# Two layers of multi-head attention and routed experts, causal attention between

A Trainium2 kernel in raw Bass, and a series of changes to it. Each change is traced through the code, then its result is given.

In each layer `stage_heads` runs two rounds over eight groups of four heads: the tensor engine writes scores to PSUM banks 2 to 5, the scalar engine takes their exponentials, and the value sums gather in bank 6. Banks 0, 1 and 7 form a ring that carries the scores for row maxima, the transposed maxima (`mT`), the transposed heads (`oT`, `OT`) and the output projection (`wo`); a prologue of `PRO` = 33 entries comes before rounds of `PER` = 148. The tensor engine counts filled entries in `ring_full`; the scalar engine reads only `mT` entries and counts them in `maxT_ready`, and the vector engine reads all others and counts them in `ring_read`, and `fill` waits on one of these two before it overwrites a bank. The expert stage then gathers token tiles through six buffers, with the GpSimd engine issuing the indirect DMAs. After layer 0 `stage_attention` runs causal attention over four sequences, with the banks handed over through the `a_` semaphores.

## The inputs

The reference program's inputs, by name, type and shape:

~~~text
L0_attn_x: float32 [4, 512, 128]
L0_attn_Wq: float32 [128, 128]
L0_attn_Wk: float32 [128, 128]
L0_attn_Wv: float32 [128, 128]
L0_ffn_ln1_g: float32 [128]
L0_ffn_ln1_b: float32 [128]
L0_ffn_ln2_g: float32 [128]
L0_ffn_ln2_b: float32 [128]
L0_ffn_wq: float32 [128, 128]
L0_ffn_bq: float32 [128]
L0_ffn_wk: float32 [128, 128]
L0_ffn_bk: float32 [128]
L0_ffn_wv: float32 [128, 128]
L0_ffn_bv: float32 [128]
L0_ffn_wo: float32 [128, 128]
L0_ffn_bo: float32 [128]
L0_ffn_gate_w: float32 [128, 8]
L0_ffn_gate_b: float32 [8]
L0_ffn_w1: float32 [8, 128, 512]
L0_ffn_b1: float32 [8, 512]
L0_ffn_w2: float32 [8, 512, 128]
L0_ffn_b2: float32 [8, 128]
~~~

## The kernel

This version passes the check below. Parts that the changes do not touch are left out, as marked.

~~~python
from contextlib import ExitStack
import numpy as np
import concourse.bass as bass
from concourse import mybir
F32 = mybir.dt.float32
BF16 = mybir.dt.bfloat16
I32 = mybir.dt.int32
U32 = mybir.dt.uint32
ALU = mybir.AluOpType
ACT = mybir.ActivationFunctionType
AX = mybir.AxisListType
P = 128
B, T = 4, 512
TT = T // P
NT = B * TT
NH, HD = 16, 8
E, F = 8, 512
FC = F // P
EPS = 1e-5
GROUP = 4
GROUPS = NH // GROUP
PARTS = 3
Q_PART = (0, 0, 0, 1, 1, 2)
K_PART = (0, 1, 2, 0, 1, 0)
RUNS = ((0, 3), (3, 2), (5, 1))
STACK = len(Q_PART) * HD
SROWS = 2 * STACK
VW = HD + 1
TILES = NT + E - 1
TILES += TILES % 2
LDQK = 4
STORED = 2 * len(RUNS) * 16
_AT, _W = {}, 0
for _name, _n in (("ident", P), ("wq", P), ("wk", P), ("wv", P), ("wo", P), ("aq", P), ("ak", P), ("av", P),
                  ("bv", P), ("bo", P), ("causal", P), ("before", P), ("ones", P), ("gate_w", E), ("gate_b", E),
                  ("g1", 1), ("b1", 1), ("g2", 1), ("b2", 1), ("bq", 1), ("bk", 1), ("iota", E), ("tile", TILES),
                  ("place", P), ("back", NT), ("row", 1), ("slot", TILES)):
    _AT[_name] = (_W, _W + _n)
    _W += _n
PARAMS = _W
DEEP = 6
SUMS = (2, 7)
BEHIND = 3
EW = F + FC * P + FC + P
PREP_ORDER = ((("x", 0), ("x", 1), ("u", 0), ("x", 2), ("u", 1), ("x", 3), ("u", 2), ("u", 3)),
              (("x", 0), ("u", 0), ("x", 1), ("u", 1), ("x", 2), ("x", 3), ("u", 2), ("u", 3)))
NEXT = {(2, 2): 0, (3, 0): 1, (3, 2): 2, (3, 3): 3, (4, 2): 4}
PREPARED = len(NEXT)
def stat_number(layer, rows, b):
    n = layer * 4 * B + 1
    if rows in ("x", "u"):
        return n + PREP_ORDER[layer].index((rows, b))
    return n + {"ffn": 2, "attn": 3}[rows] * B + b
class Tally:
    def __init__(self, sem):
        self.sem, self.n, self.base, self.per = sem, 0, None, 0
    def add(self, ins, by=1):
        ins.then_inc(self.sem, by)
        self.n += by
        return ins
    def now(self):
        return self.n if self.base is None else self.base + self.n
    def enter(self, i, per):
        self.base, self.per, self.start = i * per, per, self.n
    def leave(self, rounds):
        assert self.n - self.start == self.per, (self.n - self.start, self.per)
        self.n = self.start + rounds * self.per
        self.base = None
def ring_entries():
    order, late = {}, 0
    def put(*key):
        order[key] = len(order)
    for k in range(2 * GROUPS):
        for u in range(8):
            if not at_end(k, u):
                for y in range(2):
                    put("max", *lookahead(k, u, y))
            if u == 3:
                put("mT", k + 1)
            if u == 4 and k:
                put("oT", k - 1)
            if u == 7 and k == GROUPS:
                put("OT", 0)
            if u == 0 and k == GROUPS + 1:
                put("wo", 0)
    for what in TAIL:
        if what == "max":
            put("max", *lookahead(k, LATE[late // 2], late % 2))
            late += 1
        elif what == "oT":
            put("oT", k)
        elif what in ("OT", "wo"):
            put(what, 1)
    return order
def lookahead(k, u, y):
    e = 2 * u + y
    return k + 2, e // TT, e % TT
LATE = (6, 7)
TAIL = ("values", "max", "values", "max", "oT", "max", "OT", "max", "wo")
def at_end(k, u):
    return k == 2 * GROUPS - 1 and u in LATE
RING = ring_entries()
PER = len(RING)
RING_BANKS = (0, 1, 7)
PRO = 16 + 1 + 16
ORDER = list(RING)
DVE_READ = {key: sum(o[0] != "mT" for o in ORDER[:r + 1]) for key, r in RING.items()}
DPER = PER - 2 * GROUPS
DPRO = PRO - 1
def program(nc, x, params, experts, out):
    with ExitStack() as ctx:
        def sb(name, shape, dt=F32):
            return ctx.enter_context(nc.sbuf_tensor(name, shape, dt))
        def sem(name):
            return ctx.enter_context(nc.semaphore(name))
        q_dram = nc.dram_tensor("q_stacks", (B, NH, STACK, T), BF16).ap()
        k_dram = nc.dram_tensor("k_stacks", (B, NH, STACK, T), BF16).ap()
        n_dram = nc.dram_tensor("expert_in", (NT * P, P), F32).ap()
        y_dram = nc.dram_tensor("expert_out", ((NT + TILES) * P, P), F32).ap()
        par = sb("par", [P, PARAMS])
        X = sb("X", [P, NT, P])
        U = sb("U", [P, NT, P])
        N = sb("N", [P, NT, P])
        Nb = sb("Nb", [P, 2, TT, P])
        Y = sb("Y", [P, NT, P])
# ... lines 126 to 137 left out
        M = sb("M", [P, 2, TT, GROUP])
# ... lines 139 to 141 left out
        MT = sb("MT", [PARTS * GROUP, 2, T], BF16)
# ... lines 143 to 145 left out
        O = sb("O", [P, TT, P])
        OT = sb("OT", [P, T])
# ... lines 148 to 154 left out
        L = sb("L", [P, NT, E])
# ... lines 156 to 177 left out
        W = [flat[:, i * EW:(i + 1) * EW] for i in range(DEEP)]
# ... lines 179 to 185 left out
        PS = ctx.enter_context(nc.psum_tensor("PS", [P, 8, T], F32))
        def pr(name, rows=P):
            a, b = _AT[name]
            return par[0:rows, a:b]
        S = {n: sem(n) for n in (
# ... lines 191 to 203 left out
        def link(eng, tally, ins):
            tally.add(ins)
            eng.wait_ge(tally.sem, tally.now())
        def ring_bank(n):
            return RING_BANKS[n % 3]
        block = ctx.enter_context(nc.Block())
        @block.sync
        def _(sp):
            def load_x(b):
                sp.dma_start(X[:, b * TT:(b + 1) * TT, :],
                             x[b * T:(b + 1) * T, :].rearrange("(t p) d -> p t d", p=P)).then_inc(S[f"x_loaded{b}"], 16)
# ... lines 215 to 222 left out
            def load_stacks(i, b):
                for r in range(2):
                    for src, to in ((q_dram, Qs[i][r * STACK:(r + 1) * STACK, r::2, :]), (k_dram, Ks[i][r * STACK:(r + 1) * STACK, :, :])):
                        v = src[bass.ds(b, 1), :, :, :].rearrange("o (s r) m t -> m s (o r) t", r=2)[:, :, r, :]
                        sp.dma_start(to, v).then_inc(S[f"qk_loaded{i}"], 16)
                sp.dma_start(Vs[i][:, :, :, :].rearrange("p c h w -> p (c h w)"),
                             Vall[:, bass.ds(b, 1), :].rearrange("p o w -> p (o w)")).then_inc(S[f"v_loaded{i}"], 16)
            def load_max(n, buf, i, h0):
                sp.wait_ge(S["maxT_ready"], n)
                for p in range(PARTS):
                    sp.dma_start(Qs[i][SROWS + p:SROWS + p + 1, h0:h0 + GROUP, :],
                                 MT[p * GROUP:(p + 1) * GROUP, buf, :]).then_inc(S["max_loaded"], 16)
            def load_weights(j, i, through=None):
                e = sp.value_load(owni[0:1, bass.ds(j, 1)], min_val=0, max_val=E - 1)
                if through is not None:
                    sp.wait_ge(S["y_ready"], through)
                sp.dma_start(W[i], experts[bass.ds(e, 1), :, :].rearrange("o p w -> p (o w)")).then_inc(S[f"w_loaded{i}"], 16)
            for layer in range(2):
                for b in range(B):
# ... lines 242 to 253 left out
                    if b == 0:
# ... lines 255 to 258 left out
                        else:
                            sp.wait_ge(S["ring_full"], layer * (PRO + 2 * PER))
                        load_stacks(0, 0)
                for i in range(2):
# ... lines 263 to 301 left out
        def _(pool):
# ... lines 303 to 306 left out
            def inverse_deviations(layer, rows, b, shifted=False):
                t = slice(b * TT, (b + 1) * TT)
                n = stat_number(layer, rows, b)
                pool.wait_ge(S["stat_done"], n)
                if shifted:
                    step.add(nc.gpsimd.tensor_scalar(shift[:, t], mv[:, t, 0], -1.0, None, ALU.mult))
# ... lines 313 to 318 left out
            def last_part(layer, b):
                n = layer * B + b
                pool.wait_ge(S["mids_ready"], 2 * n + 2)
                nc.gpsimd.tensor_tensor(parts[:, b % 2, 1, 2, :], rest[:, b % 2, 1, :], parts[:, b % 2, 1, 1, :],
                                        ALU.subtract).then_inc(S["k_parts"], 1)
            def split_max(buf, ring_read):
                m, part = M[:, buf, :, :], Mp[:, buf, :, :, :]
                pool.wait_ge(S["ring_read"], ring_read)
                link(pool, step, nc.gpsimd.tensor_tensor(part[:, :, 0, :], m, zero[:, :, :], ALU.add))
                link(pool, step, nc.gpsimd.tensor_tensor(Mr[:, :, :], m, part[:, :, 0, :], ALU.subtract))
                link(pool, step, nc.gpsimd.tensor_tensor(part[:, :, 1, :], Mr[:, :, :], zero[:, :, :], ALU.add))
                nc.gpsimd.tensor_tensor(part[:, :, 2, :], Mr[:, :, :], part[:, :, 1, :], ALU.subtract).then_inc(S["max_split"], 1)
            def freed(layer, j):
                pool.wait_ge(S[f"y_stored{j % DEEP}"], 16 * (TILES // DEEP * layer + j // DEEP + 1))
                pool.sem_inc(S["yt_free"], 1)
            for layer in range(2):
                for rows, b in PREP_ORDER[layer]:
# ... lines 336 to 341 left out
                if layer == 0:
                    nc.gpsimd.memset(Qs[1][:, :, :].bitcast(F32), 0.0).then_inc(S["q_clear"], 1)
                with pool.Fori(0, 2) as it:
                    step.enter(it, 2 * GROUPS * 3)
                    for k in range(2 * GROUPS):
                        n_read = DVE_READ[("max",) + lookahead(k - 1, 7, 1)] if k else 0
                        split_max((k + 1) % 2, it * DPER + (read0 + DPRO + n_read))
                step.leave(2)
                for b in range(B):
                    inverse_deviations(layer, "ffn", b)
                pool.wait_ge(S["tokens_ready"], layer + 1)
                pool.wait_ge(S["n_stored"], 16 * B * (layer + 1))
                def fetch(j):
                    k = j % TILES
                    nc.gpsimd.indirect_dma_start(xt[:, j % DEEP, :], None, n_dram,
                                                 bass.IndirectOffsetOnAxis(tok_in[:, k:k + 1], 0)).then_inc(S[f"xt_loaded{j % DEEP}"], 16)
                for j in range(DEEP):
                    fetch(j)
                for j in range(TILES):
                    if j + DEEP <= TILES:
                        pool.wait_ge(S["xt_full"], layer * (TILES + 1) + j + 1)
                        fetch(j + DEEP)
                    pool.wait_ge(S["y_ready"], 2 + layer * TILES + j + 1)
                    nc.gpsimd.indirect_dma_start(y_dram, bass.IndirectOffsetOnAxis(tok_out[:, j:j + 1], 0),
                                                 yt[:, j % DEEP, :], None).then_inc(S[f"y_stored{j % DEEP}"], 16)
                    if j >= BEHIND:
                        freed(layer, j - BEHIND)
                for j in range(TILES - BEHIND, TILES):
                    freed(layer, j)
                if layer == 0:
                    for b in range(B):
                        inverse_deviations(layer, "attn", b)
        @block.tensor
        def _(pe):
# ... lines 376 to 398 left out
            def max_scores(slot_, i, h, c):
                return mm(PS[:, slot_, :], Qs[i][0:SROWS, h, c * P:(c + 1) * P], Ks[i][0:SROWS, h // 2, :],
                          start=True, stop=True)
            def max_columns(slot_, buf):
                bank = PS[0:PARTS * GROUP, slot_, :].bitcast(BF16)
                for c in range(TT):
                    last = nc.tensor.transpose(bank[:, c * P:(c + 1) * P],
                                               Mp[:, buf, c, :, :].rearrange("p a j -> p (a j)"), identb[:, :])
                return last
            def first_maxima(layer):
                read0 = layer * (DPRO + 2 * DPER)
                pe.wait_ge(S["qk_loaded0"], layer * 3 * 16 * LDQK + 16 * LDQK)
                for e in range(16):
                    if e >= 3:
                        pe.wait_ge(S["ring_read"], read0 + e - 2)
                    max_scores(ring_bank(e), 0, e // TT, e % TT).then_inc(S["ring_full"], 1)
            def second_maxima(layer):
                read0, splits = layer * (DPRO + 2 * DPER), layer * (1 + 2 * 2 * GROUPS)
                pe.wait_ge(S["ring_read"], read0 + 14)
                pe.wait_ge(S["max_split"], splits + 1)
                max_columns(ring_bank(16), 0).then_inc(S["ring_full"], 1)
                for e in range(16):
                    if e == 2:
                        pe.wait_ge(S["maxT_ready"], splits + 1)
                    else:
                        pe.wait_ge(S["ring_read"], read0 + 15 + e if e < 2 else read0 + 14 + e)
                    max_scores(ring_bank(17 + e), 0, GROUP + e // TT, e % TT).then_inc(S["ring_full"], 1)
            def stage_heads(layer):
                start = layer * (PRO + 2 * PER)
                splits = layer * (1 + 2 * 2 * GROUPS)
                read0 = layer * (DPRO + 2 * DPER)
                if layer == 0:
                    pe.wait_ge(S["k_ones"], 32)
                pe.wait_ge(S["rests_ready"], 2 * B * (layer + 1))
                pe.wait_ge(S["v_read"], B * (layer + 1))
                with pe.Fori(0, 2) as it:
                    def fill(key):
                        r = RING[key]
                        before = ORDER[r - 3]
                        if r >= 3 and before[0] == "mT":
                            pe.wait_ge(S["maxT_ready"], it * (2 * GROUPS) + (splits + 1 + before[1]))
                        else:
                            n = DVE_READ[before] if r >= 3 else 0
                            pe.wait_ge(S["ring_read"], it * DPER + (read0 + DPRO + n))
                        return ring_bank(PRO + r)
                    def max_pass(k, h, c):
                        kk = k % (2 * GROUPS)
                        s = fill(("max", k, h, c))
                        max_scores(s, kk // GROUPS, (kk % GROUPS) * GROUP + h, c).then_inc(S["ring_full"], 1)
                    def values(k, kc):
                        i, half, y = k // GROUPS, kc // 2, kc % 2
                        w = it * (8 * 2 * GROUPS) + (layer * 32 * 2 * GROUPS // 2 + 8 * k + 4 * half + 4 + 2)
                        pe.wait_ge(S["exp_done"], w)
                        for j in range(GROUP):
                            h = (k % GROUPS) * GROUP + j
                            last = mm(PS[32 * j:32 * j + VW, 6, :], Vs[i][:, kc, h, :],
                                      Pb[:, 4 * half + j, y, :], start=(kc == 0), stop=(kc == TT - 1))
                        if y == 1:
                            last.then_inc(S["pv_done"], 1)
                    def head_rows(k):
                        s = fill(("oT", k))
                        pe.wait_ge(S["o_read"], it * (2 * GROUPS) + (layer * 4 * GROUPS + k + 1))
                        for c in range(TT):
                            last = nc.tensor.transpose(PS[:, s, c * P:(c + 1) * P], oS[:, k % 2, c * P:(c + 1) * P], ident)
                        last.then_inc(S["ring_full"], 1)
                    def outputs_T(i):
                        s = fill(("OT", i))
                        pe.wait_ge(S["ring_read"], it * DPER + (read0 + DPRO + DVE_READ["oT", GROUPS * (i + 1) - 1]))
                        for c in range(TT):
                            last = nc.tensor.transpose(PS[:, s, c * P:(c + 1) * P], O[:, c, :], ident)
                        last.then_inc(S["ring_full"], 1)
                    def project(i):
                        s = fill(("wo", i))
                        pe.wait_ge(S["ring_read"], it * DPER + (read0 + DPRO + DVE_READ["OT", i]))
                        for c in range(TT):
                            last = mm(PS[:, s, c * P:(c + 1) * P], OT[:, c * P:(c + 1) * P], pr("wo"), start=True, stop=True)
                        last.then_inc(S["ring_full"], 1)
                    for k in range(2 * GROUPS):
# ... lines 477 to 480 left out
                        for u in range(8):
# ... lines 482 to 484 left out
                            for y in range(2):
                                kc = 2 * half + y
                                last = mm(PS[:, 2 + 2 * (u % 2) + y, :], Ks[i][0:SROWS + PARTS, h // 2, kc * P:(kc + 1) * P],
                                          Qs[i][0:SROWS + PARTS, h, :], start=True, stop=True)
                            last.then_inc(S["scores_full"], 1)
                            if not at_end(k, u):
                                if u == 0 and (k + 2) % GROUPS == 0:
                                    nxt = (k + 2) // GROUPS % 2
                                    pe.wait_ge(S[f"qk_loaded{nxt}"],
                                               it * (16 * LDQK) + 16 * LDQK * (layer * (3 - nxt) + 1 + (1 - nxt)))
                                for y in range(2):
                                    max_pass(*lookahead(k, u, y))
                            if u in (0, 2) and k:
                                values(k - 1, 2 + u // 2)
                            if u == 3:
                                s = fill(("mT", k + 1))
                                pe.wait_ge(S["max_split"], it * (2 * GROUPS) + (splits + 2 + k))
                                max_columns(s, (k + 1) % 2).then_inc(S["ring_full"], 1)
                            if u == 4 and k:
                                head_rows(k - 1)
                            if u in (5, 7):
                                values(k, u // 7)
                            if u == 7 and k == GROUPS:
                                outputs_T(0)
                            if u == 0 and k == GROUPS + 1:
                                project(0)
                    late = [lookahead(k, u, y) for u in LATE for y in range(2)]
                    chunks = [2, 3]
                    for what in TAIL:
                        if what == "values":
                            values(k, chunks.pop(0))
                        elif what == "max":
                            max_pass(*late.pop(0))
                        elif what == "oT":
                            head_rows(k)
                        elif what == "OT":
                            outputs_T(1)
                        else:
                            project(1)
            def logits(layer, b):
                pe.wait_ge(S["hT2_ready"], layer * B + b + 1)
                if b >= 2:
                    pe.wait_ge(S["logits_read"], layer * B + b - 1)
                for c in range(TT):
                    last = mm(PS[:, 4 + b % 2, c * E:(c + 1) * E], hT2[:, b, c * P:(c + 1) * P], pr("gate_w"), start=True, stop=True)
                last.then_inc(S["logits_full"], 1)
# ... lines 531 to 549 left out
            def stage_experts(layer):
                done, rounds = layer * TILES, TILES // DEEP
                turns = layer * (TILES + 1)
                def turn(i, n):
                    pe.wait_ge(S[f"xt_loaded{i}"], n)
                    nc.tensor.transpose(PS[:, i % 2, 0:P], xt[:, i, :], ident).then_inc(S["xt_full"], 1)
                turn(0, 16 * (layer * (rounds + 1) + 1))
                with pe.Fori(0, rounds) as it:
                    def result(i):
                        pe.wait_ge(S["y_ready"], it * DEEP + (done + i + 1))
                        pe.wait_ge(S["mid_ready"], it * DEEP + (done + i + 1))
                        for c in range(FC):
                            last = mm(PS[:, 4 + i % 2, 0:P], mid[i % 2][:, c, :], W[i][:, F + c * P:F + (c + 1) * P],
                                      start=(c == 0), stop=(c == FC - 1))
                        last.then_inc(S["y_full"], 1)
# ... lines 565 to 578 left out
            def stage_attention():
                def front(b, c):
                    hb = hT[:, b % 2, :]
                    if c == 0:
                        pe.wait_ge(S["a_rows"], b + 1)
                        if b:
                            pe.wait_ge(S["a_qk_read"], 2 * b)
                        for t in range(TT):
                            last = nc.tensor.transpose(PS[:, 0, t * P:(t + 1) * P], Nb[:, b % 2, t, :], ident)
                        last.then_inc(S["a_hT_filled"], 1)
                    elif c == 1:
                        pe.wait_ge(S["a_hT_ready"], b + 1)
                        if b:
                            pe.wait_ge(S["a_v_read"], b)
                        mm(PS[:, 1, :], pr("aq"), hb, start=True, stop=True).then_inc(S["a_qkv_full"], 1)
                    elif c == 2:
                        mm(PS[:, 0, :], pr("ak"), hb, start=True, stop=True).then_inc(S["a_qkv_full"], 1)
                    else:
                        pe.wait_ge(S["a_qk_read"], 2 * b + 1)
                        for t in range(TT):
                            last = mm(PS[:, 1, t * P:(t + 1) * P], hb[:, t * P:(t + 1) * P], pr("av"), start=True, stop=True)
                        last.then_inc(S["a_qkv_full"], 1)
                def scores(b, c):
                    w, n = (c + 1) * P, b * TT + c
                    if c == 0:
                        pe.wait_ge(S["a_qk_read"], 2 * (b + 1))
                    if n >= 2:
                        pe.wait_ge(S["a_exp"], n - 1)
                    mm(PS[:, 3 + c % 2, 0:w], AT_q[b % 2][:, c * P:w], AT_k[b % 2][:, 0:w],
                       start=True, stop=True).then_inc(S["a_s_full"], 1)
                def turned_read(b, c):
                    if c == TT - 1:
                        pe.wait_ge(S["a_pT3_read"], b + 1)
                    else:
                        pe.wait_ge(S["a_pT_read"], (TT - 1) * b + c + 1)
                def turn(b, c):
                    pe.wait_ge(S["a_exp"], b * TT + c + 1)
                    if b * TT + c >= 2:
                        turned_read((b * TT + c - 2) // TT, (c - 2) % TT)
                    for kc in range(c + 1):
                        last = nc.tensor.transpose(PS[:, 5 + c % 2, kc * P:(kc + 1) * P], AT_p[b % 2][:, c, kc * P:(kc + 1) * P], ident)
                    last.then_inc(S["a_pT_full"], 1)
                def sums(b, c):
                    turned_read(b, c)
                    if c == 0:
                        pe.wait_ge(S["a_v_read"], b + 1)
                        if b >= 2:
                            pe.wait_ge(S["a_o_read"], b - 1)
                    for kc in range(c + 1):
                        last = mm(PS[:, SUMS[b % 2], c * P:(c + 1) * P], AT_pT[c % 2][:, kc * P:(kc + 1) * P],
                                  AT_v[b][:, kc * P:(kc + 1) * P], start=(kc == 0), stop=(kc == c))
                    if c == TT - 1:
                        last.then_inc(S["a_o_full"], 1)
                for c in range(TT):
                    front(0, c)
# ... lines 634 to 654 left out
        def _(act):
            activation = nc.scalar.activation
            act.wait_ge(S["loaded"], 16)
            activation(amx[:, 0, 0:1], pr("row"), ACT.Exp, scale=-1.0)
            act.wait_ge(S["setup_done"], 1)
            def stage_prep(layer):
                def rows(b):
                    act.wait_ge(S["rstd_ready"], stat_number(layer, "u", b))
                    if b >= 2:
                        act.wait_ge(S["hT_filled"], layer * B + b - 1)
                    for c in range(TT):
                        t = b * TT + c
                        last = activation(Nb[:, b % 2, c, :], U[:, t, :], ACT.Identity, bias=shift[:, t:t + 1], scale=rstd[:, t, :])
                    last.then_inc(S["rows_ready"], 1)
                def turned(b):
                    act.wait_ge(S["hT_filled"], layer * B + b + 1)
                    activation(hT[:, b % 2, :], PS[:, 2, :], ACT.Identity, bias=pr("b1"), scale=pr("g1")).then_inc(S["hT_ready"], 1)
                def firsts(b):
                    n = layer * B + b
                    if n >= 2:
                        act.wait_ge(S[f"parts_stored{b % 2}"], n // 2 * STORED)
                    for j, bias in ((0, "bq"), (1, "bk")):
                        act.wait_ge(S["qkv_filled"], 3 * n + 1 + j)
                        activation(parts[:, b % 2, j, 0, :], PS[:, 3 + j, :], ACT.Identity, bias=pr(bias)).then_inc(S["firsts_ready"], 1)
                def mids(b):
                    for j in range(2):
                        act.wait_ge(S["rests_ready"], 2 * (layer * B + b) + j + 1)
                        activation(parts[:, b % 2, j, 1, :], rest[:, b % 2, j, :], ACT.Copy).then_inc(S["mids_ready"], 1)
                rows(0)
                turned(0)
# ... lines 685 to 688 left out
                    mids(b - 1)
                    if b < B - 1:
                        rows(b + 1)
                    firsts(b)
                mids(B - 1)
            def stage_heads(layer):
                start = layer * (PRO + 2 * PER)
                act.wait_ge(S["ring_full"], start + 17)
                activation(MT[:, 0, :], PS[0:PARTS * GROUP, ring_bank(16), :].bitcast(BF16)[:, 0:T], ACT.Copy).then_inc(S["maxT_ready"], 1)
                with act.Fori(0, 2) as it:
                    def filled(key):
                        act.wait_ge(S["ring_full"], it * PER + (start + PRO + RING[key] + 1))
                        return ring_bank(PRO + RING[key])
                    def read_heads(k):
                        act.wait_ge(S["pv_done"], it * (4 * GROUPS) + (layer * 8 * GROUPS + 2 * k + 2 + 2))
                        activation(oS[:, k % 2, :], PS[:, 6, :], ACT.Copy).then_inc(S["o_read"], 1)
                    for k in range(2 * GROUPS):
                        for u in range(8):
                            half = u // 4
                            act.wait_ge(S["scores_full"], it * (16 * GROUPS) + (layer * 32 * GROUPS + 8 * k + u + 1))
                            if u % 4 == 0:
                                act.wait_ge(S["pv_done"], it * (4 * GROUPS) + (layer * 8 * GROUPS + 2 * k + half + 1))
                            activation(Pb[:, u, :, :], PS[:, 2 + 2 * (u % 2):4 + 2 * (u % 2), :], ACT.Exp,
                                       scale=float(HD) ** -0.5).then_inc(S["exp_done"], 1)
                            if u == 2 and k:
                                read_heads(k - 1)
                            if u == 3:
                                s = filled(("mT", k + 1))
                                activation(MT[:, (k + 1) % 2, :], PS[0:PARTS * GROUP, s, :].bitcast(BF16)[:, 0:T],
                                           ACT.Copy).then_inc(S["maxT_ready"], 1)
                    read_heads(2 * GROUPS - 1)
            def stage_routing(layer):
                for b in range(B):
                    act.wait_ge(S["hT2_filled"], layer * B + b + 1)
                    activation(hT2[:, b, :], PS[:, b, :], ACT.Identity, bias=pr("b2"), scale=pr("g2")).then_inc(S["hT2_ready"], 1)
            def stage_experts(layer):
                with act.Fori(0, TILES // DEEP) as it:
                    for i in range(DEEP):
                        act.wait_ge(S["mid_full"], it * DEEP + (layer * TILES + i + 1))
                        for c in range(FC):
                            last = activation(mid[i % 2][:, c, :], PS[:, 2 + i % 2, c * P:(c + 1) * P], ACT.Relu,
                                              bias=W[i][:, 2 * F + c:2 * F + c + 1])
                        last.then_inc(S["mid_ready"], 1)
            def stage_attention():
                def front(b, c):
                    if c == 0:
                        act.wait_ge(S["a_hT_filled"], b + 1)
                        activation(hT[:, b % 2, :], PS[:, 0, :], ACT.Copy).then_inc(S["a_hT_ready"], 1)
                        return
                    act.wait_ge(S["a_qkv_full"], b * 3 + c)
                    if c == 1:
                        activation(AT_q[b % 2], PS[:, 1, :], ACT.Copy, scale=float(P) ** -0.5).then_inc(S["a_qk_read"], 1)
                    elif c == 2:
                        activation(AT_k[b % 2], PS[:, 0, :], ACT.Copy).then_inc(S["a_qk_read"], 1)
                    else:
                        activation(AT_v[b], PS[:, 1, :], ACT.Copy).then_inc(S["a_v_read"], 1)
                for c in range(TT):
                    front(0, c)
                for s in range(B + 1):
                    for c in range(TT):
                        if s < B:
                            w = (c + 1) * P
                            act.wait_ge(S["a_max"], s * TT + c + 1)
                            activation(AT_p[s % 2][:, c, 0:w], PS[:, 3 + c % 2, 0:w], ACT.Exp, bias=amx[:, s % 2, c:c + 1],
                                       accum_out=asum[:, s, c:c + 1]).then_inc(S["a_exp"], 1)
                        if s and c == TT - 1:
                            act.wait_ge(S["a_pT_full"], (s - 1) * TT + c + 1)
                            activation(AT_pT[c % 2], PS[:, 5 + c % 2, :], ACT.Copy).then_inc(S["a_pT3_read"], 1)
                        if s < B - 1:
                            front(s + 1, c)
            for layer in range(2):
                stage_prep(layer)
                stage_heads(layer)
                stage_routing(layer)
                stage_experts(layer)
                if layer == 0:
                    stage_attention()
        @block.vector
        def _(dve):
# ... lines 768 to 772 left out
            def setup():
                dve.wait_ge(S["loaded"], 16)
                link(dve, step, v.tensor_copy(identb[:, :], pr("ident")))
                for name, n in (("pv_done", 2), ("exp_done", 2), ("y_ready", 2),
                                ("yt_free", DEEP), ("setup_done", 1)):
                    dve.sem_inc(S[name], n)
            def statistics(layer, rows, b, src):
                for t in range(b * TT, (b + 1) * TT):
                    step.add(v.bn_stats(stats[:, t, :], src[:, t, :]))
                dve.wait_ge(step.sem, step.now())
                for t in range(b * TT, (b + 1) * TT):
                    last = v.bn_aggr(mv[:, t, :], stats[:, t, :])
                last.then_inc(S["stat_done"], 1)
            def normalise(layer, rows, b, dst, src):
                dve.wait_ge(S["rstd_ready"], stat_number(layer, rows, b))
                for c in range(TT):
                    t = b * TT + c
                    last = v.tensor_scalar(dst[:, c, :], src[:, t, :], mv[:, t, 0:1], rstd[:, t, :], ALU.subtract, ALU.mult)
                return last
# ... lines 792 to 800 left out
            def stage_prep(layer):
# ... lines 802 to 812 left out
                def thirds(b):
                    n = layer * B + b
                    dve.wait_ge(S["mids_ready"], 2 * n + 1)
                    v.tensor_tensor(parts[:, b % 2, 0, 2, :], rest[:, b % 2, 0, :], parts[:, b % 2, 0, 1, :],
                                    ALU.subtract).then_inc(S["q_parts"], 1)
                for i in range(2 * B):
                    if layer == 0 or i >= PREPARED:
                        prep_statistics(layer, i)
                    if layer == 0 and i == 3:
                        setup()
                if layer == 0:
# ... lines 824 to 830 left out
            def row_max(slot_, buf, h, c):
                v.tensor_reduce(M[:, buf, c, h:h + 1], PS[:, slot_, :], AX.X, ALU.max, negate=True).then_inc(S["ring_read"], 1)
            def first_maxima(layer):
                for e in range(16):
                    dve.wait_ge(S["ring_full"], layer * (PRO + 2 * PER) + e + 1)
                    row_max(ring_bank(e), 0, e // TT, e % TT)
            def second_maxima(layer):
                for e in range(16):
                    dve.wait_ge(S["ring_full"], layer * (PRO + 2 * PER) + 17 + e + 1)
                    row_max(ring_bank(17 + e), 1, e // TT, e % TT)
            def stage_heads(layer):
                start = layer * (PRO + 2 * PER)
                read0 = layer * (DPRO + 2 * DPER)
                with dve.Fori(0, 2) as it:
                    step.enter(it, 2 * GROUPS + 2)
                    def filled(key):
                        dve.wait_ge(S["ring_full"], it * PER + (start + PRO + RING[key] + 1))
                        return ring_bank(PRO + RING[key])
                    def max_pass(k, h, c):
                        row_max(filled(("max", k, h, c)), k % 2, h, c)
                    def normalise_heads(k):
                        s = filled(("oT", k))
                        bank = PS[:, s, :].rearrange("p (c j w) -> p c j w", c=TT, j=GROUP)
                        link(dve, step, v.reciprocal(rden[:, :, :, :], bank[:, :, :, HD:HD + 1]))
                        h0 = (k % GROUPS) * GROUP * HD
                        v.tensor_tensor(O[:, :, h0:h0 + GROUP * HD].rearrange("p c (j d) -> p c j d", d=HD),
                                        bank[:, :, :, 0:HD], rden[:, :, :, :].to_broadcast([P, TT, GROUP, HD]),
                                        ALU.mult).then_inc(S["ring_read"], 1)
                    def outputs_T(i):
                        s = filled(("OT", i))
                        v.tensor_copy(OT[:, :], PS[:, s, :]).then_inc(S["ring_read"], 1)
                    def project(i):
                        s = filled(("wo", i))
                        Ub = U[:, bass.ds((it * 2 + i) * TT, TT), :]
                        bo = pr("bo").unsqueeze(1).to_broadcast([P, TT, P])
                        v.tensor_tensor(tmp[:, :, :], PS[:, s, :].rearrange("p (c d) -> p c d", d=P), bo, ALU.add)\
                            .then_inc(S["ring_read"], 1)
                        dve.wait_ge(S["ring_read"], it * DPER + (read0 + DPRO + DVE_READ["wo", i]))
                        link(dve, step, v.tensor_tensor(Ub, Ub, tmp[:, :, :], ALU.add))
                    for k in range(2 * GROUPS):
                        for u in range(8):
                            if not at_end(k, u):
                                for y in range(2):
                                    max_pass(*lookahead(k, u, y))
                            if u == 4 and k:
                                normalise_heads(k - 1)
                            if u == 7 and k == GROUPS:
                                outputs_T(0)
                            if u == 0 and k == GROUPS + 1:
                                project(0)
                    late = [lookahead(k, u, y) for u in LATE for y in range(2)]
                    for what in TAIL:
                        if what == "max":
# ... lines 884 to 893 left out
                def rows(b):
                    normalise(layer, "ffn", b, N[:, b * TT:(b + 1) * TT, :], U).then_inc(S["n_ready"], 1)
# ... lines 896 to 962 left out
            def stage_experts(layer):
# ... lines 964 to 967 left out
                def turned(i, n):
                    dve.wait_ge(S["xt_full"], n)
                    v.tensor_scalar(xT[i % 2][:, :], PS[:, i % 2, 0:P], pr("g2"), pr("b2"), ALU.mult, ALU.add).then_inc(S["xT_ready"], 1)
                turns = layer * (TILES + 1)
                turned(0, turns + 1)
                with dve.Fori(0, rounds) as it:
                    def result(i):
                        dve.wait_ge(S["yt_free"], it * DEEP + (done + i + 1))
                        dve.wait_ge(S["y_full"], it * DEEP + (done + i + 1))
                        v.tensor_tensor(yt[:, i, :], PS[:, 4 + i % 2, 0:P], W[i][:, 2 * F + FC:EW], ALU.add).then_inc(S["y_ready"], 1)
# ... lines 978 to 982 left out
            def add_half(dst, src):
                return v.scalar_tensor_tensor(dst.rearrange("p t d -> p (t d)"), src.rearrange("p t d -> p (t d)"), 0.5,
                                              dst.rearrange("p t d -> p (t d)"), ALU.mult, ALU.add)
            def finish_ffn(layer, b):
                dve.wait_ge(S[f"y_loaded{b}"], 16 * (layer + 1))
                t = slice(b * TT, (b + 1) * TT)
                add_half(X[:, t, :], Y[:, t, :]).then_inc(S["ffn_done"], 1)
            def stage_attention():
                def updated(b):
                    finish_ffn(0, b)
                    dve.wait_ge(S["ffn_done"], b + 1)
                    statistics(0, "attn", b, X)
                def rows(b):
                    if b >= 2:
                        dve.wait_ge(S["a_hT_filled"], b - 1)
                    normalise(0, "attn", b, Nb[:, b % 2, :, :], X).then_inc(S["a_rows"], 1)
                def maxima(b, c):
                    w = (c + 1) * P
                    dve.wait_ge(S["a_s_full"], b * TT + c + 1)
                    bank = PS[:, 3 + c % 2, :]
                    link(dve, step, v.tensor_tensor(bank[:, w - P:w], bank[:, w - P:w], pr("causal"), ALU.add))
                    v.tensor_reduce(amx[:, b % 2, c:c + 1], bank[:, 0:w], AX.X, ALU.max, negate=True).then_inc(S["a_max"], 1)
                def turned(b, c):
                    w = (c + 1) * P
                    dve.wait_ge(S["a_pT_full"], b * TT + c + 1)
                    v.tensor_copy(AT_pT[c % 2][:, 0:w], PS[:, 5 + c % 2, 0:w]).then_inc(S["a_pT_read"], 1)
                def add_up(b):
                    dve.wait_ge(S["a_o_full"], b + 1)
                    t = slice(b * TT, (b + 1) * TT)
                    link(dve, step, v.reciprocal(arec[:, :, 0], asum[:, b, :]))
                    v.tensor_tensor(tmp[:, :, :], PS[:, SUMS[b % 2], :].rearrange("p (c d) -> p c d", d=P),
                                    arec[:, :, :].to_broadcast([P, TT, P]), ALU.mult).then_inc(S["a_o_read"], 1)
                    dve.wait_ge(S["a_o_read"], b + 1)
                    link(dve, step, v.tensor_tensor(X[:, t, :], X[:, t, :], tmp[:, :, :], ALU.add))
# ... lines 1017 to 1044 left out
def kernel(**inputs):
# ... lines 1046 to 1077 left out
    aps = [nc.dram_tensor(n, v.shape, F32, kind="ExternalInput").ap() for n, v in arrays.items()]
    out = nc.dram_tensor("out", (B * T, P), F32, kind="ExternalOutput").ap()
# ... lines 1080 to 1083 left out
~~~

## The check

Each version is built for the chip and then run in the instruction-level simulator with its race detector on. The run must end, and the outputs must be finite and agree with the reference within bounds. A version can fail by a data race (a PSUM bank conflict among them), a semaphore race, a deadlock, NaN or inf, wrong values, a read of memory that it has not written, or a refusal by the build. The simulator fills memory that was never written with NaN and refuses most reads of bytes that still belong to an earlier tile.

## Change 1, to the kernel above

~~~diff
--- before.py
+++ after.py
@@ -67,14 +67,16 @@
         self.n = self.start + rounds * self.per
         self.base = None
 def ring_entries():
-    order, late = {}, 0
+    order, late = [], 0
     def put(*key):
-        order[key] = len(order)
+        order.append(key)
     for k in range(2 * GROUPS):
         for u in range(8):
             if not at_end(k, u):
                 for y in range(2):
                     put("max", *lookahead(k, u, y))
+            if (k, u) in SKIPS:
+                put("skip", k)
             if u == 3:
                 put("mT", k + 1)
             if u == 4 and k:
@@ -99,11 +101,15 @@
 TAIL = ("values", "max", "values", "max", "oT", "max", "OT", "max", "wo")
 def at_end(k, u):
     return k == 2 * GROUPS - 1 and u in LATE
-RING = ring_entries()
-PER = len(RING)
+SKIPS = ((2, 6), (6, 6))
+SLOTS = ring_entries()
+assert len(SLOTS) % 3 == 0
 RING_BANKS = (0, 1, 7)
 PRO = 16 + 1 + 16
-ORDER = list(RING)
+ORDER = [key for key in SLOTS if key[0] != "skip"]
+RING = {key: r for r, key in enumerate(ORDER)}
+PER = len(RING)
+BANK = {key: RING_BANKS[(PRO + r) % 3] for r, key in enumerate(SLOTS)}
 DVE_READ = {key: sum(o[0] != "mT" for o in ORDER[:r + 1]) for key, r in RING.items()}
 DPER = PER - 2 * GROUPS
 DPRO = PRO - 1
@@ -438,9 +444,9 @@
                         if r >= 3 and before[0] == "mT":
                             pe.wait_ge(S["maxT_ready"], it * (2 * GROUPS) + (splits + 1 + before[1]))
                         else:
-                            n = DVE_READ[before] if r >= 3 else 0
+                            n = DVE_READ[before] if r >= 3 else r - 2
                             pe.wait_ge(S["ring_read"], it * DPER + (read0 + DPRO + n))
-                        return ring_bank(PRO + r)
+                        return BANK[key]
                     def max_pass(k, h, c):
                         kk = k % (2 * GROUPS)
                         s = fill(("max", k, h, c))
@@ -698,7 +704,7 @@
                 with act.Fori(0, 2) as it:
                     def filled(key):
                         act.wait_ge(S["ring_full"], it * PER + (start + PRO + RING[key] + 1))
-                        return ring_bank(PRO + RING[key])
+                        return BANK[key]
                     def read_heads(k):
                         act.wait_ge(S["pv_done"], it * (4 * GROUPS) + (layer * 8 * GROUPS + 2 * k + 2 + 2))
                         activation(oS[:, k % 2, :], PS[:, 6, :], ACT.Copy).then_inc(S["o_read"], 1)
@@ -845,7 +851,7 @@
                     step.enter(it, 2 * GROUPS + 2)
                     def filled(key):
                         dve.wait_ge(S["ring_full"], it * PER + (start + PRO + RING[key] + 1))
-                        return ring_bank(PRO + RING[key])
+                        return BANK[key]
                     def max_pass(k, h, c):
                         row_max(filled(("max", k, h, c)), k % 2, h, c)
                     def normalise_heads(k):
~~~

The change adds two `skip` slots to the ring, takes banks from `BANK` by slot, and shortens the first three waits of `fill` to `r - 2`. Two things are to be checked: whether the wait on `ORDER[r - 3]` covers the last reader of `BANK[key]` after a skip, and whether the `r - 2` waits cover the last readers of those banks in the prologue or previous round.

`SKIPS` puts the first skip in slot 51: at k == 2 the maxima of u == 6 take slots 49 and 50, those of u == 7 take 52 and 53. `BANK` gives slot 52 `RING_BANKS[(33 + 52) % 3]`, bank 1, where slot 49 also lies. `fill` keeps `r = RING[key]`, and `RING` does not number skips, so slot 52 has r = 51 and `before` is `ORDER[48]`, the second maximum of u == 5, in bank 0. `DVE_READ[before]` is 46, while the `row_max` of slot 49 is read 47. The wait is one read short.

The first three waits hold. The prologue's last vector reads, 30 to 32 of `DPRO` = 32, lie in banks 0, 1 and 7. A round of 150 slots ends with `OT`, a maximum and `wo` in the same three banks, and `r - 2` asks for 138, 139 and 140 of `DPER` = 140.

After the skip, then, `max_scores` may write bank 1 while the vector engine still reduces slot 49 there, with nothing ordering the two.

Verdict: it fails with a data race.

Result: the version failed with a data race.

~~~text
PsumBankConflict: PSUM bank conflict (core 0): DVE READ(PS) and the earlier PE WRITE(PS) both use PSUM bank 1, partitions 0-31, and nothing orders them: the earlier instruction is PE instruction #227 and engine DVE is only synchronized with PE instructions through #223. Two engines may not access one 2048-byte PSUM bank within the same 32-partition quadrant at the same time, reads included and whether or not their bytes overlap (here partitions 0-127 on PE and 0-127 on DVE): the bank is one single-ported RAM per partition and the hardware does not arbitrate. On trn2 the NEFF runs to completion and NRT reports TRAINIUM_NC_ERROR_TYPE_PSUM_COLLISION (NRT_EXEC_COMPLETED_WITH_ERR, code 1004), a colliding read can return corrupted data and a colliding Activation or DVE write is mostly dropped; measured for every pairing of a PE write, an Activation read or write and a DVE read or write in one block, clean across quadrants and across banks. Order the two with a semaphore wait, or put them on different banks. (neuron-cc's scheduler fences such pairs, in a pass concourse does not run; Tile serializes the accesses to each PSUM bank.)
[cut]
~~~

## Change 2, to the kernel above

~~~diff
--- before.py
+++ after.py
@@ -67,14 +67,16 @@
         self.n = self.start + rounds * self.per
         self.base = None
 def ring_entries():
-    order, late = {}, 0
+    order, late = [], 0
     def put(*key):
-        order[key] = len(order)
+        order.append(key)
     for k in range(2 * GROUPS):
         for u in range(8):
             if not at_end(k, u):
                 for y in range(2):
                     put("max", *lookahead(k, u, y))
+            if (k, u) in SKIPS:
+                put("skip", k)
             if u == 3:
                 put("mT", k + 1)
             if u == 4 and k:
@@ -99,11 +101,15 @@
 TAIL = ("values", "max", "values", "max", "oT", "max", "OT", "max", "wo")
 def at_end(k, u):
     return k == 2 * GROUPS - 1 and u in LATE
-RING = ring_entries()
-PER = len(RING)
+SKIPS = ((2, 6), (6, 6))
+SLOTS = ring_entries()
+assert len(SLOTS) % 3 == 0
 RING_BANKS = (0, 1, 7)
 PRO = 16 + 1 + 16
-ORDER = list(RING)
+ORDER = [key for key in SLOTS if key[0] != "skip"]
+RING = {key: r for r, key in enumerate(ORDER)}
+PER = len(RING)
+BANK = {key: RING_BANKS[(PRO + r) % 3] for r, key in enumerate(SLOTS)}
 DVE_READ = {key: sum(o[0] != "mT" for o in ORDER[:r + 1]) for key, r in RING.items()}
 DPER = PER - 2 * GROUPS
 DPRO = PRO - 1
@@ -433,12 +439,12 @@
                 pe.wait_ge(S["v_read"], B * (layer + 1))
                 with pe.Fori(0, 2) as it:
                     def fill(key):
-                        r = RING[key]
-                        before = ORDER[r - 3]
+                        r = SLOTS.index(key)
+                        before = SLOTS[r - 3] if r < 3 or SLOTS[r - 3][0] != "skip" else SLOTS[r - 6]
                         if r >= 3 and before[0] == "mT":
                             pe.wait_ge(S["maxT_ready"], it * (2 * GROUPS) + (splits + 1 + before[1]))
                         else:
-                            n = DVE_READ[before] if r >= 3 else 0
+                            n = DVE_READ[before] if r >= 3 else r - 2
                             pe.wait_ge(S["ring_read"], it * DPER + (read0 + DPRO + n))
                         return ring_bank(PRO + r)
                     def max_pass(k, h, c):
@@ -698,7 +704,7 @@
                 with act.Fori(0, 2) as it:
                     def filled(key):
                         act.wait_ge(S["ring_full"], it * PER + (start + PRO + RING[key] + 1))
-                        return ring_bank(PRO + RING[key])
+                        return BANK[key]
                     def read_heads(k):
                         act.wait_ge(S["pv_done"], it * (4 * GROUPS) + (layer * 8 * GROUPS + 2 * k + 2 + 2))
                         activation(oS[:, k % 2, :], PS[:, 6, :], ACT.Copy).then_inc(S["o_read"], 1)
@@ -845,7 +851,7 @@
                     step.enter(it, 2 * GROUPS + 2)
                     def filled(key):
                         dve.wait_ge(S["ring_full"], it * PER + (start + PRO + RING[key] + 1))
-                        return ring_bank(PRO + RING[key])
+                        return BANK[key]
                     def max_pass(k, h, c):
                         row_max(filled(("max", k, h, c)), k % 2, h, c)
                     def normalise_heads(k):
~~~

The change adds two `skip` slots to the ring, makes `fill` find bank and predecessor in `SLOTS`, and gives its first three waits `r - 2`. Two things are to be checked: whether `before` names the last real occupant of the bank around each skip, and whether the `r - 2` waits cover the last readers of those banks in the prologue or previous round.

`SLOTS` holds 150 entries, with skips in slots 51 and 126. `fill` takes `r = SLOTS.index(key)` and returns `ring_bank(PRO + r)`, the same arithmetic that fills `BANK`, from which both readers take their bank. Slots 52 and 53 find slots 49 and 50 three back, in banks 1 and 7 as they are. Slot 54 finds the skip there and takes `SLOTS[r - 6]`, slot 48, the last real occupant of bank 0; slots 127 to 129 find 124, 125 and 123 the same way. `DVE_READ` and `RING` are built from `ORDER`, without skips, so the waits count only increments that are made.

The prologue's entries 30, 31 and 32 lie in banks 0, 1 and 7 and are vector reads 30, 31 and 32; `r - 2` added to `DPRO` = 32 asks for exactly these. A round ends with `OT`, a maximum and `wo` in slots 147 to 149, again banks 0, 1 and 7, and the next round asks for 138, 139 and 140 of `DPER` = 140. Every bank's last reader is waited for.

Verdict: it passes the check.

Result: the version passed the check.

## Change 3, to the kernel above

~~~diff
--- before.py
+++ after.py
@@ -358,8 +358,8 @@
                 for j in range(DEEP):
                     fetch(j)
                 for j in range(TILES):
-                    if j + DEEP <= TILES:
-                        pool.wait_ge(S["xt_full"], layer * (TILES + 1) + j + 1)
+                    if j + DEEP < TILES:
+                        pool.wait_ge(S["xt_full"], layer * TILES + j + 1)
                         fetch(j + DEEP)
                     pool.wait_ge(S["y_ready"], 2 + layer * TILES + j + 1)
                     nc.gpsimd.indirect_dma_start(y_dram, bass.IndirectOffsetOnAxis(tok_out[:, j:j + 1], 0),
@@ -494,16 +494,16 @@
                                                it * (16 * LDQK) + 16 * LDQK * (layer * (3 - nxt) + 1 + (1 - nxt)))
                                 for y in range(2):
                                     max_pass(*lookahead(k, u, y))
-                            if u in (0, 2) and k:
-                                values(k - 1, 2 + u // 2)
+                            if u in (1, 2) and k:
+                                values(k - 1, u + 1)
                             if u == 3:
                                 s = fill(("mT", k + 1))
                                 pe.wait_ge(S["max_split"], it * (2 * GROUPS) + (splits + 2 + k))
                                 max_columns(s, (k + 1) % 2).then_inc(S["ring_full"], 1)
-                            if u == 4 and k:
+                            if u == 5 and k:
                                 head_rows(k - 1)
-                            if u in (5, 7):
-                                values(k, u // 7)
+                            if u in (6, 7):
+                                values(k, u - 6)
                             if u == 7 and k == GROUPS:
                                 outputs_T(0)
                             if u == 0 and k == GROUPS + 1:
~~~

The change drops the last `fetch` of each layer, counts `xt_full` by `TILES` per layer, and moves `values` and `head_rows` to other units on the tensor engine. Two things are to be checked: whether the fetches and `xt_full` counts match the turns that `stage_experts` makes, and whether the tensor engine fills ring entries in the order that `RING` gives the vector engine.

`TILES` is 24 and `DEEP` is 6, so `if j + DEEP < TILES` leaves 24 fetches a layer, four into slot 0. `turn(0, 16 * (layer * (rounds + 1) + 1))`, with four rounds, counts five into slot 0, and `turns = layer * (TILES + 1)` counts 25. That is one fault, but `stage_experts` runs after `stage_heads`, where another is met first.

At k == 1 `RING` numbers the maxima of u == 4 as 26 and 27, `oT` as 28 and the maxima of u == 5 as 29 and 30. The tensor engine now calls `head_rows` at u == 5, after entries 29 and 30. `normalise_heads(0)` waits for 29 increments of `ring_full` in the round, and the 29th now comes from entry 29.

The vector engine then reads bank 1 before the transposes. The first half of the bank on partitions 0 to 11 holds entry 25, the bf16 parts of the maxima, and the rest old scores. `v.reciprocal` into `rden` expects positive sums of exponentials; instead it meets remainders of `split_max`, and a zero remainder gives infinity.

Verdict: it produces NaN or inf.

Result: the version produced NaN or inf.

~~~text
NonfiniteError: rden has 32 nonfinite elements, 0.1953125%
~~~
